# A change to a kernel

A Trainium2 kernel in Tile for eight cores. Each change is traced through the code before it is run; then its result is given, and at the end why.

## The inputs

From the reference program:

~~~python
kernel_name = 'mk_sandwich_d1_jaxref_r2_826f98'
_drawn_inputs = setup_float32
def setup_float32(seed: int=0):
    np.random.seed(seed)
    _w = jnp.asarray
    def _L0_attn_setup():
        import math
        import jax, jax.numpy as jnp
        import numpy as np
        N_HEAD = 16
        STEP_DIM = 4
        def _make_mask(T):
            m = jnp.tril(jnp.ones((T, T), dtype=jnp.float32))
            cols = jnp.arange(T)
            keep_col = cols % STEP_DIM != STEP_DIM - 1
            return m * keep_col[None, :].astype(jnp.float32)
        key = jax.random.key(0)
        ks = jax.random.split(key, 9)
        B, T, C = (2, 1024, 512)
        s = 1.0 / math.sqrt(C)
        return {'x': jax.random.normal(ks[0], (B, T, C), dtype=jnp.float32), 'Wq': jax.random.normal(ks[1], (C, C), dtype=jnp.float32) * s, 'bq': jnp.zeros((C,), dtype=jnp.float32), 'Wk': jax.random.normal(ks[2], (C, C), dtype=jnp.float32) * s, 'bk': jnp.zeros((C,), dtype=jnp.float32), 'Wv': jax.random.normal(ks[3], (C, C), dtype=jnp.float32) * s, 'bv': jnp.zeros((C,), dtype=jnp.float32), 'Wp': jax.random.normal(ks[4], (C, C), dtype=jnp.float32) * s, 'bp': jnp.zeros((C,), dtype=jnp.float32)}
    _L0_attn_in = _L0_attn_setup()
    def _L0_ffn_setup():
        import jax, jax.numpy as jnp
        import numpy as np
        NUM_OPS, B, T, D = (8, 8, 256, 512)
        key = jax.random.key(0)
        k1, k2, k3, k4 = jax.random.split(key, 4)
        x = jax.random.normal(k1, (B, T, D), dtype=jnp.float32)
        W = jax.random.normal(k2, (NUM_OPS, D, D), dtype=jnp.float32) * 0.02
        b = jnp.zeros((NUM_OPS, D), dtype=jnp.float32)
        logits = 0.001 * jax.random.normal(k3, (NUM_OPS,), dtype=jnp.float32)
        u = jax.random.uniform(k4, (NUM_OPS,), dtype=jnp.float32, minval=1e-06, maxval=1.0 - 1e-06)
        return {'x': x, 'W': W, 'b': b, 'logits': logits, 'u': u}
    _L0_ffn_in = _L0_ffn_setup()
    _d = {'L0_attn_x': _L0_attn_in['x'], 'L0_attn_Wq': _L0_attn_in['Wq'], 'L0_attn_bq': _L0_attn_in['bq'], 'L0_attn_Wk': _L0_attn_in['Wk'], 'L0_attn_bk': _L0_attn_in['bk'], 'L0_attn_Wv': _L0_attn_in['Wv'], 'L0_attn_bv': _L0_attn_in['bv'], 'L0_attn_Wp': _L0_attn_in['Wp'], 'L0_attn_bp': _L0_attn_in['bp'], 'L0_ffn_W': _L0_ffn_in['W'], 'L0_ffn_b': _L0_ffn_in['b'], 'L0_ffn_logits': _L0_ffn_in['logits'], 'L0_ffn_u': _L0_ffn_in['u']}
    _x0 = _d['L0_attn_x']
    _d['L0_attn_x'] = jax.random.normal(jax.random.fold_in(jax.random.key(0), 1), (4, 2048, 512), dtype=_x0.dtype)
    del _x0
    return _d
def setup_float32(seed=0):
    import zlib
    import numpy as np
    out = dict(_drawn_inputs(seed))
    spreads = {'L0_attn_bq': (0.0, 0.1),
     'L0_attn_bk': (0.0, 0.1),
     'L0_attn_bv': (0.0, 0.1),
     'L0_attn_bp': (0.0, 0.1),
     'L0_ffn_b': (0.0, 0.1)}
    factors = {}
    for name, (base, spread) in spreads.items():
        noise = np.random.default_rng([zlib.crc32(name.encode()), seed]).standard_normal(out[name].shape)
        drawn = base * np.exp(spread * noise) if base else spread * noise
        out[name] = jnp.asarray(drawn.astype(out[name].dtype))
    for name, factor in factors.items():
        out[name] = (out[name] * factor).astype(out[name].dtype)
    return out
def setup_inputs():
    return {k: jnp.asarray(v).astype(jnp.bfloat16) for k, v in setup_float32(0).items()}
~~~

## The kernel

This version passes the check below. Lines that stand in the diff are not repeated here, as marked.

~~~python
import numpy as np
import concourse.bass as bass
import concourse.tile as tile
from concourse import mybir
from concourse.libnrt import PhysicalAddress, get_dma_mask_from_physical, logical_to_physical_core_id
BF = mybir.dt.bfloat16
F32 = mybir.dt.float32
ACT = mybir.ActivationFunctionType
OP = mybir.AluOpType
PSUM = bass.MemoryType.PSUM
NCORE = 8
D = 512
NH = 16
HD = 32
NCH = 4
CU = 64
QC = 256
KC = 384
EPS = 1e-5
SCALE = 1.0 / float(np.sqrt(HD))
DIAG = [(0, 256), (84, 172), (168, 88)]
BAND = 88
NP = 8
# ... lines 24 to 40 stand in the diff
    for u in range(32):
        for r in range(4):
            out[4 * u + r, 64 * (r % 2) + 32 * (r // 2) + u] = 1.0
    return out
def kernel(tc, ins, outs):
    nc = tc.nc
# ... lines 47 to 53 stand in the diff
    def pool(name, bufs=1, space=None):
        cm = tc.tile_pool(name=name, bufs=bufs, space=space) if space else tc.tile_pool(name=name, bufs=bufs)
        p = cm.__enter__()
        ctx.append(cm)
        return p
    const = pool("const")
    big = pool("big")
    work = pool("work", 2)
    xpool = pool("xpool", 5)
    xnpool = pool("xnpool", 8)
    small = pool("small", 6)
    ppool = pool("ppool", NP)
    ps_s = pool("ps_s", 3, PSUM)
# ... lines 67 to 96 stand in the diff
        eng.dma_start(out=w_sb[n][:], in_=ins[f"L0_attn_W{n}"].rearrange("(a p) e -> p a e", p=128))
# ... lines 98 to 104 stand in the diff
    bkf = const.tile([128, 4], F32, name="bkf")
    bv = const.tile([128, D], BF, name="bv")
    bp = const.tile([128, D], BF, name="bp")
# ... lines 108 to 134 stand in the diff
    epst = const.tile([128, 1], F32, name="epst")
    nc.vector.memset(epst[:], EPS)
    lg = small.tile([1, 8], BF, name="lg")
    uu = small.tile([1, 8], BF, name="uu")
    nc.gpsimd.dma_start(out=lg[:], in_=ins["L0_ffn_logits"][:].unsqueeze(0))
    nc.gpsimd.dma_start(out=uu[:], in_=ins["L0_ffn_u"][:].unsqueeze(0))
    l1 = small.tile([1, 8], F32, name="l1")
    l2 = small.tile([1, 8], F32, name="l2")
    nc.scalar.activation(l1[:], uu[:], ACT.Ln)
    nc.scalar.activation(l2[:], l1[:], ACT.Ln, scale=-1.0)
    mx = small.tile([1, 1], F32, name="mx")
    nc.vector.reduce_max(mx[:], lg[:], axis=mybir.AxisListType.X)
    sh = small.tile([1, 8], F32, name="sh")
    nc.vector.tensor_scalar(sh[:], lg[:], mx[:], None, OP.subtract)
    ex = small.tile([1, 8], F32, name="ex")
    se = small.tile([1, 1], F32, name="se")
    nc.scalar.activation(ex[:], sh[:], ACT.Exp, accum_out=se[:])
    lse = small.tile([1, 1], F32, name="lse")
    nc.scalar.activation(lse[:], se[:], ACT.Ln)
    sc0 = small.tile([1, 8], F32, name="sc0")
    nc.vector.tensor_scalar(sc0[:], sh[:], lse[:], None, OP.subtract)
    score = small.tile([1, 8], F32, name="score")
    nc.vector.tensor_tensor(score[:], sc0[:], l2[:], OP.subtract)
    m8 = small.tile([1, 8], F32, name="m8")
    i8 = small.tile([1, 8], mybir.dt.uint32, name="i8")
    nc.vector.max_with_indices(m8[:], i8[:], score[:])
    i8i = small.tile([1, 8], mybir.dt.int32, name="i8i")
    nc.vector.tensor_copy(i8i[:], i8[:])
    _, vals = nc.values_load_multi_w_load_instructions(i8i[0:1, 0:1], engines=[mybir.EngineType.SP], min_val=0, max_val=7, skip_runtime_bounds_check_because="an index of the eight scores")
    idx = vals[0]
    w_f = const.tile([128, 4, D], BF, name="w_f")
    b_f = const.tile([128, D], BF, name="b_f")
    nc.sync.dma_start(out=w_f[:], in_=ins["L0_ffn_W"][bass.ds(idx, 1)].rearrange("o (a p) e -> p (o a) e", p=128))
    bfr = const.tile([1, D], BF, name="bfr")
    nc.vector.memset(b_f[:], 0.0)
    nc.sync.dma_start(out=bfr[:], in_=ins["L0_ffn_b"][bass.ds(idx, 1)])
    row0 = const.tile([128, 128], BF, name="row0")
    nc.vector.memset(row0[:], 0.0)
    nc.vector.memset(row0[0:1, :], 1.0)
    def center(w, row, brow, a):
        v = w[:, a] if a < 4 else brow[:]
        n = 128 if a < 4 else 1
        st = small.tile([128, 6], F32, name="st")
        mv = small.tile([128, 2], F32, name="mvc")
        nc.vector.bn_stats(st[0:n], v)
        nc.vector.bn_aggr(mv[0:n], st[0:n])
        nc.vector.tensor_scalar(v if a < 4 else row[0:1, :], v, mv[0:n, 0:1], None, OP.subtract)
    pow_c = const.tile([128, 4], F32, name="pow_c")
    nc.gpsimd.memset(pow_c[:], -0.5)
    def rstd_of(mv, n, on_act):
        r = small.tile([128, n], F32, name="rs%d" % n)
        if on_act:
            l = small.tile([128, n], F32, name="rl%d" % n)
            nc.scalar.activation(l[:], mv[:, :, 1], ACT.Ln, bias=epst[:])
            nc.scalar.activation(r[:], l[:], ACT.Exp, scale=-0.5)
        else:
            e = small.tile([128, n], F32, name="re%d" % n)
            nc.gpsimd.tensor_scalar(e[:], mv[:, :, 1], EPS, None, OP.add)
            nc.gpsimd.tensor_tensor(r[:], e[:], pow_c[:, 0:n], OP.pow)
        return r
    def stats(mv, i, v):
# ... lines 196 to 212 stand in the diff
            nc.gpsimd.memset(pd[1][i][k][:, :, 128 : DIAG[2][0]], 0.0)
    yT = [big.tile([128, 4, QC], BF, name=f"yT{c}") for c in range(NCH)]
    def copy_on(eng, dst, src):
        if eng == "act":
            nc.scalar.copy(dst, src)
        else:
            nc.vector.tensor_copy(dst, src)
    def transpose_to(xns, dests, ptile, engs):
        for i, xn in enumerate(xns):
            ptb = ptile[:].bitcast(BF)[:, D * i : D * i + D].rearrange("p (a r) -> p a r", a=4)
            for a in range(4):
                nc.tensor.transpose(ptb[:, a], xn[:, 128 * a : 128 * a + 128], ident[:])
        for i, ds in enumerate(dests):
            ptb = ptile[:].bitcast(BF)[:, D * i : D * i + D].rearrange("p (a r) -> p a r", a=4)
            for k, ((lo, n), dst) in enumerate(ds):
                src = ptb[:, :, lo : lo + n]
                if len(dst.shape) == 4:
                    src = src.rearrange("p a (s u) -> p a s u", s=dst.shape[2])
                copy_on(engs[(i + k) % len(engs)], dst, src)
    def mps_pro():
        t = ps_s.tile([128, 2, 512], F32, name="S")
        return t[:, 0]
    def mps_small():
        t = ps_m.tile([128, 512], F32, name="M")
# ... lines 237 to 250 stand in the diff
            self.part = ln_dests(b)[lo:hi]
            self.on_act, self.mps, self.engs = on_act, mps, engs
        def stats(self):
            n = len(self.part)
            self.mv = small.tile([128, n, 2], F32, name="mvx%d" % n)
            for i in range(n):
                stats(self.mv, i, self.part[i][0])
            self.rstd = rstd_of(self.mv, n, self.on_act)
        def norm(self):
            self.xns = []
            for i, (v, _) in enumerate(self.part):
                xn = xnpool.tile([128, D], BF, name="xn")
                nc.vector.tensor_scalar(xn[:], v, self.mv[:, i, 0:1], self.rstd[:, i : i + 1], OP.subtract, OP.mult)
                self.xns.append(xn)
        def turn(self):
            transpose_to(self.xns, [d for _, d in self.part], self.mps(), self.engs)
    def evict_bias(dst, src, bias, on_act):
        if on_act:
# ... lines 269 to 295 stand in the diff
        full = full[1:]
        while full:
            steps.append(full[:2])
            full = full[2:]
        return steps
    turn = [0, 0]
    def scores(c, g, step):
        st = [ps_s.tile([128, 2, 512], F32, name="S") for _ in range(2)]
        for i, (kc, j, q0) in enumerate(step):
# ... lines 305 to 311 stand in the diff
        if lo:
            t = 0 if step[0][1] == 1 else 1
            pts = pd[t][turn[t] % 2]
            turn[t] += 1
        else:
            pts = [ppool.tile([128, 2, 512], BF, name="P") for _ in range(2)]
        for k in range(2):
            nc.scalar.activation(pts[k][:, :, lo:hi], st[k][:, :, lo:hi], ACT.Exp, scale=SCALE)
        for k in range(2):
            for i, (kc, j, q0) in enumerate(step):
                if kc == c:
# ... lines 323 to 329 stand in the diff
        for i, (kc, j, q0) in enumerate(step):
# ... lines 331 to 337 stand in the diff
        rec = recs[:, 4 * c + g].rearrange("p (b h) -> p b h", b=2)
        nc.vector.reciprocal(rec, acc[:, :, :, HD])
        nc.vector.tensor_tensor(
            Y[c % 2][:, :, g].rearrange("p b (h d) -> p b h d", h=4), acc[:, :, :, 0:HD],
            rec.unsqueeze(3).to_broadcast([128, 2, 4, HD]), OP.mult)
    def turn_group(c, g, ptile):
        p2 = ptile[:, 0:QC].rearrange("p (b r) -> p b r", b=2)
        for b in range(2):
            nc.tensor.matmul(p2[:, b], Y[c % 2][:, b, g], perm[:], start=True, stop=True, skip_group_check=True)
        nc.vector.tensor_copy(
            yT[c][:, g].rearrange("p (z b u) -> p b z u", z=4, b=2), p2.rearrange("p b (z u) -> p b z u", z=4))
    def turn_y(c, b, ptile, eng="dve"):
        p4 = ptile.rearrange("p (g r) -> p g r", g=4)
        for g in range(4):
            nc.tensor.matmul(p4[:, g], Y[c % 2][:, b, g], perm[:], start=True, stop=True, skip_group_check=True)
        copy_on(
            eng, yT[c][:].rearrange("p g (z u) -> p g z u", z=4)[:, :, :, 32 * b : 32 * b + 32],
            p4.rearrange("p g (z u) -> p g z u", z=4))
    o_sb = x_own
    junk = work.tile([128, D], BF, name="junk")
    class Tail:
        def __init__(self, c, k, on_act):
            self.c, self.k, self.on_act = c, k, on_act
        def rest(self, v):
            mv = small.tile([128, 1, 2], F32, name="mvt")
            stats(mv, 0, v)
            return mv, rstd_of(mv, 1, self.on_act)
        def take(self, p):
            if not self.on_act:
                t = xpool.tile([128, D], F32, name="t")
                self.t = t[:]
                nc.vector.tensor_copy(self.t, p)
                _, self.rstd = self.rest(self.t)
                return
            self.t = p
            sq = small.tile([128, 1], F32, name="sq")
            r = small.tile([128, 1], F32, name="rl1")
            self.rstd = small.tile([128, 1], F32, name="rs1")
            nc.scalar.activation(junk[:], p, ACT.Square, accum_out=sq[:])
            nc.scalar.activation(r[:], sq[:], ACT.Ln, bias=epst[:], scale=1.0 / D)
            nc.scalar.activation(self.rstd[:], r[:], ACT.Exp, scale=-0.5)
        def proj(self):
            c, k = self.c, self.k
            y4 = yT[c][:].rearrange("p g (k e) -> p g k e", k=2)
            pp = mps_pro() if self.on_act else mps_small()
            nc.tensor.matmul(pp, row0[:], bp[:], start=True, stop=False)
            if self.on_act:
                self.pp = pp
                for g in range(3):
                    nc.tensor.matmul(pp, y4[:, g, k], w_sb["p"][:, g], start=False, stop=False)
                return
            for g in range(4):
                nc.tensor.matmul(pp, y4[:, g, k], w_sb["p"][:, g], start=False, stop=g == 3)
            self.take(pp)
        def proj_last(self):
            y4 = yT[self.c][:].rearrange("p g (k e) -> p g k e", k=2)
            nc.tensor.matmul(self.pp, y4[:, 3, self.k], w_sb["p"][:, 3], start=False, stop=True)
            self.take(self.pp)
        def add(self):
            self.x1 = x1 = xpool.tile([128, D], F32, name="x1")
            nc.vector.scalar_tensor_tensor(x1[:], self.t, self.rstd[:], x_own[self.c][:, self.k], OP.mult, OP.add)
            self.mv, self.rstd = self.rest(x1[:])
        def norm(self):
            self.xn = xn = xnpool.tile([128, D], BF, name="xn")
            nc.vector.tensor_scalar(xn[:], self.x1[:], self.mv[:, 0, 0:1], self.rstd[:], OP.subtract, OP.mult)
        def turn(self):
            self.xnT = work.tile([128, 4, 128], BF, name="xnT")
            transpose_to([self.xn], [[((0, 128), self.xnT[:])]], mps_pro() if self.on_act else mps_small(), ["act" if self.on_act else "dve"])
        def ffn(self):
            pf = mps_pro() if self.on_act else mps_small()
            nc.tensor.matmul(pf, row0[:], b_f[:], start=True, stop=False)
            for a in range(4):
                nc.tensor.matmul(pf, self.xnT[:, a], w_f[:, a], start=False, stop=a == 3)
            self.take(pf)
        def out(self):
# ... lines 413 to 419 stand in the diff
            for arm in tc.SwitchCoreId([mybir.EngineType.Pool], n=512):
                rank = arm.logical % 8
                base = arm.logical - rank
                node = arm.node_id_4
                dst = logical_to_physical_core_id(base, node, trn_type="TRN2")
                pa = PhysicalAddress.from_phys(dst)
                if rank != 0:
                    m = get_dma_mask_from_physical(arm.pa.phys, dst)
                    for s in range(2):
                        cc.remote_dma(
                            recv[c][rank // 2, :, rank % 2, s, lo:hi],
                            o_sb[c][64 * s : 64 * s + 64, ks].rearrange("p k d -> p (k d)"),
                            remote_sem=sem, pid=pa.pnc, routing_id=pa.rid, dma_engine_mask=m,
                        )
        def receive(c, ks=slice(0, 2), sem=None):
            sem = cc.sems[c if sem is None else sem]
            lo, hi = ks.start * D, ks.stop * D
            for arm in tc.SwitchCoreId([mybir.EngineType.Pool], n=512):
                rank = arm.logical % 8
                base = arm.logical - rank
                node = arm.node_id_4
                dst = logical_to_physical_core_id(base, node, trn_type="TRN2")
                if rank == 0:
                    cc.wait_entry_barrier(synchronizes=[])
                    total = 0
                    for r in range(1, NCORE):
                        src = logical_to_physical_core_id(base + r, node, trn_type="TRN2")
                        total += 2 * get_dma_mask_from_physical(src, dst).bit_count()
                    cc.wait_inc(sem, total, acquire=[recv[c][:, :, :, :, lo:hi]])
        def store(c, ks=slice(0, 2), own=True):
            lo, hi = ks.start * D, ks.stop * D
            if own:
                for s in range(2):
                    nc.sync.dma_start(
                        out=recv[c][0, :, 0, s, lo:hi], in_=o_sb[c][64 * s : 64 * s + 64, ks].rearrange("p k d -> p (k d)"))
                return
            for arm in tc.SwitchCoreId([mybir.EngineType.SP], n=512):
                if arm.logical % 8:
                    continue
                if hi - lo == 2 * D:
                    nc.sync.dma_start(
                        out=out_v[c].rearrange("b u h s e -> b (u h s e)"),
                        in_=recv[c][:, :, :, :, :].rearrange("b u h s e -> b (u h s e)"))
                else:
                    for b in range(2):
# ... lines 465 to 476 stand in the diff
            return lambda: center(w_sb["p"], bp, bpr, a)
# ... lines 478 to 485 stand in the diff
                send(c)
                store(c)
            return f
        def RV(c):
            def f():
                receive(c)
                store(c, own=False)
            return f
        def TG(g):
# ... lines 495 to 569 stand in the diff
        E = mybir.EngineType
        with tc.manual_schedule(engines={E.PE, E.Activation}):
            warm_at = [mps_small()]
            def keep_warm(n):
                for _ in range(n):
                    nc.tensor.matmul(warm_at[0], row0[:], bp[:], start=True, stop=True, skip_group_check=True)
            keep_warm(20)
            R0[0].stats()
            for i in range(4):
                if i < 3:
                    R0[i + 1].stats()
# ... lines 581 to 596 stand in the diff
                    if not pending:
                        return
                    c, g, step, pts, q, first, last = pending.pop(0)
                    if first:
                        q["acc"] = ps_pv.tile([128, 2, 4, HD + 1], F32, name="acc")
                    values(g, step, pts, q["acc"], first, last)
# ... lines 603 to 608 stand in the diff
                    q = {}
                    for i, step in enumerate(steps):
                        rounds.append((c, g, step, q, i == 0, i == len(steps) - 1))
                for r, (c_, g, step, q, first, last) in enumerate(rounds):
                    pts = scores(c, g, step)
                    pending.append((c, g, step, pts, q, first, last))
                    n = len(pending) - LAG
                    if n > 0 and not (pending[0][5] and len(pending) < LAG + 2):
                        flush(min(n, 2))
                    for f in beside[c][r]:
                        f()
            flush(len(pending) - 1)
            for k in range(2):
                T[3][k].proj()
            flush(1)
            warm_at[0] = mps_pro()
            keep_warm(2)
            turn_group(3, 3, mps_small())
            for k in range(2):
                T[3][k].proj_last()
            RV(2)()
            keep_warm(8)
            for k in range(2):
                T[3][k].add()
            for k in range(2):
                T[3][k].norm()
                T[3][k].turn()
                keep_warm(3)
            for k in range(2):
                T[3][k].ffn()
            for k in range(2):
                T[3][k].out()
                send(3, slice(k, k + 1), 3 + k)
                store(3, slice(k, k + 1))
            for k in range(2):
                receive(3, slice(k, k + 1), 3 + k)
                store(3, slice(k, k + 1), own=False)
    for cm in reversed(ctx):
        cm.__exit__(None, None, None)
~~~

## The check

Each version is built for the chip and then run in the instruction-level simulator with its race detector on. The run must end, and the outputs must be finite and agree with the reference within bounds. A version can fail by a data race, a semaphore race, a deadlock, NaN or inf, wrong values, a read of memory that it has not written, or a refusal by the build. The simulator fills memory that was never written with NaN and refuses most reads of bytes that still belong to an earlier tile. Tile gives a tile its slot at its first write; tiles of one tag take their slots in the order in which the code first writes them, while other ready work may be reordered; a deadlock over slots is found when the kernel is built.

## Change 1, to the kernel above

~~~diff
--- before.py
+++ after.py
@@ -24,17 +24,21 @@
 LAG = 2
 def input_shard_spec():
     return {"L0_attn_x": (("core_a", "core_b"), None, None)}
+def _key_time(p, i, key):
+    j, w = divmod(key, 128)
+    own = w // 64 == i
+    u, r = divmod(64 * j + w % 64, 3)
+    return 8 * u + 4 * (p if own else 1 - p) + r
 def _mask_table():
-    out = np.zeros((2, 128, 3, BAND), np.float32)
+    out = np.zeros((2, 128, 2, 3, BAND), np.float32)
     for p in range(2):
-        for j in range(3):
-            for k in range(128):
-                key = 128 * j + k
-                u, s = divmod(key, 6)
-                t_key = 8 * u + (4 * (1 - p) + s if s < 3 else 4 * p + s - 3)
-                for q in range(BAND):
-                    uq, r = divmod(DIAG[j][0] + q, 4)
-                    out[p, k, j, q] = float(t_key <= 8 * uq + 4 * p + r)
+        for i in range(2):
+            for j in range(3):
+                for k in range(128):
+                    t_key = _key_time(p, i, 128 * j + k)
+                    for q in range(BAND):
+                        uq, r = divmod(DIAG[j][0] + q, 4)
+                        out[p, k, i, j, q] = float(t_key <= 8 * uq + 4 * p + r)
     return out
 def _row_order():
     out = np.zeros((128, 128), np.float32)
@@ -47,7 +51,7 @@
     x, out = ins["L0_attn_x"], outs[0]
     pid = nc.partition_id()
     par = pid % 2
-    mask_dram = nc.inline_tensor(_mask_table().reshape(2, 128, 3 * BAND), name="causal_masks")
+    mask_dram = nc.inline_tensor(_mask_table().reshape(2, 128, 6 * BAND), name="causal_masks")
     perm_dram = nc.inline_tensor(_row_order(), name="row_order")
     ident_dram = nc.inline_tensor(np.eye(128, dtype=np.float32), name="ident128")
     ctx = []
@@ -67,30 +71,13 @@
     ps_pv = pool("ps_pv", 1, PSUM)
     ps_m = pool("ps_m", 1, PSUM)
     xo_d = x[0].rearrange("(c u h s k) d -> h c s u (k d)", c=NCH, u=CU, h=2, s=2, k=2)
-    xe_d = x[0].rearrange("(c u h r) d -> h c r u d", c=NCH, u=CU, h=2, r=4)
-    x_own, x_o01, x_o2 = [], [], []
-    for c in range(NCH):
-        x_own.append(big.tile([128, 2, D], BF, name=f"x_own{c}"))
-        x_o01.append(big.tile([128, D], BF, name=f"x_o01_{c}"))
-        if c % 2 == 0:
-            x_o2.append(big.tile([128, D], BF, name=f"x_o2_{c // 2}"))
+    x_own = [big.tile([128, 2, D], BF, name=f"x_own{c}") for c in range(NCH)]
     def load_own(c, eng):
         for s in range(2):
             eng.dma_start(
                 out=x_own[c][64 * s : 64 * s + 64].rearrange("p k d -> p (k d)"),
                 in_=xo_d[bass.ds(par, 1), c, s].rearrange("o u e -> (o u) e"),
             )
-    def load_o01(c, eng):
-        for s in range(2):
-            eng.dma_start(
-                out=x_o01[c][64 * s : 64 * s + 64],
-                in_=xe_d[bass.ds(1 - par, 1), c, s].rearrange("o u e -> (o u) e"),
-            )
-    def load_o2(c, eng):
-        eng.dma_start(
-            out=x_o2[c // 2][64 * (c % 2) : 64 * (c % 2) + 64],
-            in_=xe_d[bass.ds(1 - par, 1), c, 2].rearrange("o u e -> (o u) e"),
-        )
     w_sb = {}
     def load_w(n, eng):
         w_sb[n] = const.tile([128, 4, D], BF, name=f"w_{n}")
@@ -98,7 +85,7 @@
     ident_f = const.tile([128, 128], F32, name="ident_f")
     ident = const.tile([128, 128], BF, name="ident")
     perm = const.tile([128, 128], BF, name="perm")
-    masks = const.tile([128, 3, BAND], BF, name="masks")
+    masks = const.tile([128, 2, 3, BAND], BF, name="masks")
     bq = const.tile([128, 4], BF, name="bq")
     bk = const.tile([128, 4], BF, name="bk")
     bqf = const.tile([128, 4], F32, name="bqf")
@@ -108,27 +95,21 @@
     bpr = const.tile([1, D], BF, name="bpr")
     nc.vector.memset(bp[:], 0.0)
     load_own(0, nc.sync)
-    load_o01(0, nc.scalar)
-    load_o2(0, nc.scalar)
-    load_o2(1, nc.sync)
+    load_own(1, nc.scalar)
     nc.gpsimd.dma_start(out=ident[:], in_=ident_dram[:, :])
     nc.scalar.preload_act_table_set("natural_log_exp_and_others")
     load_w("k", nc.sync)
     with nc.allow_non_contiguous_dma("bias columns"):
         nc.sync.dma_start(out=bk[:], in_=ins["L0_attn_bk"].rearrange("(a p) -> p a", p=128))
+        load_w("v", nc.sync)
+        nc.sync.dma_start(out=bv[:], in_=ins["L0_attn_bv"][:].partition_broadcast(128))
         load_w("q", nc.sync)
         nc.sync.dma_start(out=bq[:], in_=ins["L0_attn_bq"].rearrange("(a p) -> p a", p=128))
-    load_own(1, nc.sync)
-    load_o01(1, nc.sync)
-    load_w("v", nc.sync)
-    nc.sync.dma_start(out=bv[:], in_=ins["L0_attn_bv"][:].partition_broadcast(128))
-    nc.gpsimd.dma_start(out=masks[:].rearrange("p j q -> p (j q)"), in_=mask_dram[bass.ds(par, 1)].rearrange("o p e -> (o p) e"))
+    nc.gpsimd.dma_start(out=masks[:].rearrange("p i j q -> p (i j q)"), in_=mask_dram[bass.ds(par, 1)].rearrange("o p e -> (o p) e"))
     nc.sync.dma_start(out=bpr[:], in_=ins["L0_attn_bp"][:].unsqueeze(0))
     nc.gpsimd.dma_start(out=perm[:], in_=perm_dram[:, :])
     for c in (2, 3):
         load_own(c, nc.sync)
-        load_o01(c, nc.sync)
-        load_o2(c, nc.sync)
     load_w("p", nc.sync)
     nc.vector.tensor_copy(bkf[:], bk[:])
     nc.vector.tensor_copy(bqf[:], bq[:])
@@ -196,17 +177,27 @@
         st = small.tile([128, 6], F32, name="st")
         nc.vector.bn_stats(st[:], v)
         nc.vector.bn_aggr(mv[:, i], st[:])
-    xTk = [big.tile([128, 4, KC], BF, name=f"xTk{c}") for c in range(NCH)]
-    xTd = [big.tile([128, 4, CU], BF, name=f"xTd{c}") for c in range(NCH)]
-    QT = [[big.tile([128, QC], BF, name=f"QT{c}_{g}") for g in range(4)] for c in range(NCH)]
-    KT = [[big.tile([128, KC], BF, name=f"KT{c}_{g}") for g in range(4)] for c in range(NCH)]
-    V = [[big.tile([128, NH, HD + 1], BF, name=f"V{c}_{j}") for j in range(3)] for c in range(NCH)]
+    NB = NCH // 2
+    xTo = [big.tile([128, 4, 2, 3 * CU], BF, name=f"xTo{b}") for b in range(NB)]
+    xTd = [big.tile([128, 4, 2, CU], BF, name=f"xTd{b}") for b in range(NB)]
+    QTB = [[big.tile([128, 2 * QC], BF, name=f"QT{b}_{g}") for g in range(4)] for b in range(NB)]
+    KTB = [big.tile([128, 2 * 1600], BF, name=f"KT{b}") for b in range(NB)]
+    VB = [big.tile([128, 2, 3, NH, HD + 1], BF, name=f"V{b}") for b in range(NB)]
+    yT = [big.tile([128, 4, QC], BF, name=f"yT{c}") for c in range(NCH)]
+    def KT(c, g, j):
+        o = 1536 * (c % 2) + 128 * (3 * g + j)
+        return KTB[c // 2][:, o : o + 128]
+    def own_keys(b, i):
+        return KTB[b][:, 1536 * i : 1536 * i + 1536].rearrange("p (t h w) -> p t h w", h=2, w=64)
+    def QT(c, g):
+        return QTB[c // 2][g][:, QC * (c % 2) : QC * (c % 2) + QC]
+    def V(c, j):
+        return VB[c // 2][:, c % 2, j]
     Y = [big.tile([128, 2, 4, 4 * HD], BF, name=f"Y{c % 2}") for c in range(2)]
     pd = [[[big.tile([128, 2, 512], BF, name=f"pd{t}_{i}_{k}") for k in range(2)] for i in range(2)] for t in range(2)]
     recs = big.tile([128, 16, 8], F32, name="recs")
-    for c in range(NCH):
-        for j in range(3):
-            nc.gpsimd.memset(V[c][j][:, :, HD : HD + 1], 1.0)
+    for b in range(NB):
+        nc.gpsimd.memset(VB[b][:, :, :, :, HD : HD + 1], 1.0)
     for i in range(2):
         for k in range(2):
             nc.gpsimd.memset(pd[0][i][k][:, :, 0 : DIAG[1][0]], 0.0)
@@ -237,14 +228,10 @@
         return t[:]
     def ln_dests(b):
         jobs = []
-        for c in (2 * b, 2 * b + 1):
-            kv = xTk[c][:].rearrange("p a (u s) -> p a s u", s=6)
-            jobs.append((x_own[c][:, 0], [((0, 64), kv[:, :, 3]), ((64, 64), kv[:, :, 5])]))
-            jobs.append((x_own[c][:, 1], [((0, 64), kv[:, :, 4]), ((64, 64), xTd[c][:])]))
-            jobs.append((x_o01[c][:], [((0, 128), kv[:, :, 0:2])]))
-            if c % 2 == 0:
-                kv2 = xTk[c + 1][:].rearrange("p a (u s) -> p a s u", s=6)
-                jobs.append((x_o2[b][:], [((0, 64), kv[:, :, 2]), ((64, 64), kv2[:, :, 2])]))
+        for i in range(2):
+            kv = xTo[b][:, :, i].rearrange("p a (u r) -> p a r u", r=3)
+            jobs.append((x_own[2 * b + i][:, 0], [((0, 128), kv[:, :, 0:3:2])]))
+            jobs.append((x_own[2 * b + i][:, 1], [((0, 64), kv[:, :, 1]), ((64, 64), xTd[b][:, :, i])]))
         return jobs
     class Rows:
         def __init__(self, b, lo, hi, on_act, mps, engs):
@@ -269,27 +256,34 @@
             nc.scalar.activation(dst, src, ACT.Identity, bias=bias)
         else:
             nc.vector.tensor_scalar(dst, src, bias, None, OP.add)
-    def keys_of(c, g, mps, on_act=False):
+    def keys_of(b, g, mps, on_act=False):
         cols = slice(128 * g, 128 * g + 128)
         pk = mps()
         for a in range(4):
-            nc.tensor.matmul(pk[:, 0:KC], w_sb["k"][:, a, cols], xTk[c][:, a], start=a == 0, stop=a == 3)
-        evict_bias(KT[c][g][:], pk[:, 0:KC], bkf[:, g : g + 1], on_act)
-    def queries_of(c, g, mps, on_act=False):
-        xk6 = xTk[c][:].rearrange("p a (u s) -> p a u s", s=6)
+            nc.tensor.matmul(pk[:, 0:KC], w_sb["k"][:, a, cols], xTo[b][:, a].rearrange("p i k -> p (i k)"), start=a == 0, stop=a == 3)
+        dst = KTB[b][:].rearrange("p (i x) -> p i x", i=2)[:, :, 384 * g : 384 * g + 384]
+        evict_bias(
+            dst.rearrange("p i (j h w) -> p i j h w", h=2, w=64)[:, :, :, 0],
+            pk[:, 0:KC].rearrange("p (i j w) -> p i j w", i=2, w=64), bkf[:, g : g + 1], on_act)
+    def queries_of(b, g, mps, on_act=False):
         cols = slice(128 * g, 128 * g + 128)
         pq = mps()
-        pq4 = pq[:, 0:QC].rearrange("p (u r) -> p u r", r=4)
+        pq4 = pq.rearrange("p (u r) -> p u r", r=4)
         for a in range(4):
-            nc.tensor.matmul(pq4[:, :, 0:3], w_sb["q"][:, a, cols], xk6[:, a, :, 3:6], start=a == 0, stop=a == 3, skip_group_check=True)
-            nc.tensor.matmul(pq4[:, :, 3], w_sb["q"][:, a, cols], xTd[c][:, a], start=False, stop=a == 3, skip_group_check=True)
-        evict_bias(QT[c][g][:], pq[:, 0:QC], bqf[:, g : g + 1], on_act)
-    def vals_of(c, j, mps):
+            nc.tensor.matmul(pq4[:, :, 0:3], w_sb["q"][:, a, cols], xTo[b][:, a].rearrange("p i (u r) -> p (i u) r", r=3), start=a == 0, stop=a == 3, skip_group_check=True)
+            nc.tensor.matmul(pq4[:, :, 3], w_sb["q"][:, a, cols], xTd[b][:, a].rearrange("p i u -> p (i u)"), start=False, stop=a == 3, skip_group_check=True)
+        evict_bias(QTB[b][g][:], pq, bqf[:, g : g + 1], on_act)
+    def vals_of(b, j, mps):
         pv = mps()
         for a in range(4):
-            nc.tensor.matmul(pv[:, 0:D], xTk[c][:, a, 128 * j : 128 * j + 128], w_sb["v"][:, a], start=a == 0, stop=a == 3)
-        nc.vector.tensor_tensor(
-            V[c][j][:, :, 0:HD], pv[:, 0:D].rearrange("p (h d) -> p h d", h=NH), bv[:].rearrange("p (h d) -> p h d", h=NH), OP.add)
+            for i in range(2):
+                nc.tensor.matmul(
+                    pv[64 * i : 64 * i + 64, 0:D], xTo[b][:, a, i, 64 * j : 64 * j + 64], w_sb["v"][:, a],
+                    start=a == 0, stop=a == 3, skip_group_check=True)
+        for i in range(2):
+            rows = slice(64 * i, 64 * i + 64)
+            nc.vector.tensor_tensor(
+                VB[b][rows, i, j, :, 0:HD], pv[rows, 0:D].rearrange("p (h d) -> p h d", h=NH), bv[rows].rearrange("p (h d) -> p h d", h=NH), OP.add)
     def quad_steps(c):
         full = [(kc, j, 0) for kc in range(c) for j in range(3)]
         steps = [[(c, 1, DIAG[1][0]), (c, 0, 0)], [(c, 2, DIAG[2][0])] + full[:1]]
@@ -305,7 +299,7 @@
             for h in range(4):
                 rows = slice(32 * h, 32 * h + 32)
                 nc.tensor.matmul(
-                    st[h // 2][:, h % 2, QC * i + q0 : QC * i + QC], KT[kc][g][rows, 128 * j : 128 * j + 128], QT[c][g][rows, q0:QC],
+                    st[h // 2][:, h % 2, QC * i + q0 : QC * i + QC], KT(kc, g, j)[rows], QT(c, g)[rows, q0:QC],
                     start=True, stop=True, skip_group_check=True,
                 )
         lo, hi = step[0][2], QC * len(step)
@@ -323,7 +317,7 @@
                     o = QC * i + q0
                     nc.gpsimd.tensor_tensor(
                         pts[k][:, :, o : o + BAND], pts[k][:, :, o : o + BAND],
-                        masks[:, j].unsqueeze(1).to_broadcast([128, 2, BAND]), OP.mult,
+                        masks[:, c % 2, j].unsqueeze(1).to_broadcast([128, 2, BAND]), OP.mult,
                     )
         return pts
     def values(g, step, pts, acc, first, last):
@@ -331,7 +325,7 @@
             for h in range(4):
                 for b in range(q0 // 128, 2):
                     nc.tensor.matmul(
-                        acc[:, b, h], pts[h // 2][:, h % 2, QC * i + 128 * b : QC * i + 128 * b + 128], V[kc][j][:, 4 * g + h],
+                        acc[:, b, h], pts[h // 2][:, h % 2, QC * i + 128 * b : QC * i + 128 * b + 128], V(kc, j)[:, 4 * g + h],
                         start=first and i == 0 and h == 0 and b == 0, stop=last and i == len(step) - 1, skip_group_check=True,
                     )
     def normalise(c, g, acc):
@@ -413,7 +407,26 @@
             nc.vector.scalar_tensor_tensor(o_sb[self.c][:, self.k], self.t, self.rstd[:], self.x1[:], OP.mult, OP.add)
     recv = [nc.dram_tensor(f"recv{c}", [NCORE // 2, CU, 2, 2, 2 * D], BF) for c in range(NCH)]
     out_v = out.rearrange("b (c u h s k) d -> c b u h s (k d)", c=NCH, u=CU, h=2, s=2, k=2)
-    with tc.collective(replica_groups=[list(range(8))], shared_outs=[r[:, :, :, :, :] for r in recv], sems=NCH + 1) as cc:
+    with tc.collective(replica_groups=[list(range(8))], shared_outs=[r[:, :, :, :, :] for r in recv] + [t[:] for t in KTB + VB], sems=NCH + 1 + NCH) as cc:
+        def kv_sem(b, i):
+            return cc.sems[NCH + 1 + 2 * b + i]
+        def send_kv(b):
+            for arm in tc.SwitchCoreId([mybir.EngineType.Pool], n=512):
+                rank = arm.logical % 8
+                dst = logical_to_physical_core_id(arm.logical - rank + (rank ^ 1), arm.node_id_4, trn_type="TRN2")
+                pa = PhysicalAddress.from_phys(dst)
+                m = get_dma_mask_from_physical(arm.pa.phys, dst)
+                for i in range(2):
+                    k = own_keys(b, i)
+                    mine, there = slice(64 * i, 64 * i + 64), slice(64 - 64 * i, 128 - 64 * i)
+                    for to, fr in ((k[:, :, 1 - i], k[:, :, i]), (VB[b][there, i], VB[b][mine, i])):
+                        cc.remote_dma(to, fr, remote_sem=kv_sem(b, i), pid=pa.pnc, routing_id=pa.rid, dma_engine_mask=m)
+        def wait_kv(b, i):
+            for arm in tc.SwitchCoreId([mybir.EngineType.Pool], n=512):
+                rank = arm.logical % 8
+                src = logical_to_physical_core_id(arm.logical - rank + (rank ^ 1), arm.node_id_4, trn_type="TRN2")
+                cc.wait_entry_barrier(synchronizes=[])
+                cc.wait_inc(kv_sem(b, i), 2 * get_dma_mask_from_physical(src, arm.pa.phys).bit_count(), acquire=[KTB[b][:], VB[b][:]])
         def send(c, ks=slice(0, 2), sem=None):
             sem = cc.sems[c if sem is None else sem]
             lo, hi = ks.start * D, ks.stop * D
@@ -465,12 +478,12 @@
                         nc.sync.dma_start(
                             out=out_v[c][2 * b : 2 * b + 2, :, :, :, lo:hi].rearrange("b u h s e -> b (u h s) e"),
                             in_=recv[c][2 * b : 2 * b + 2, :, :, :, lo:hi].rearrange("b u h s e -> b (u h s) e"))
-        def K(c, g):
-            return lambda: keys_of(c, g, mps_small if c > 1 or g > 1 and c else mps_pro, c < 2)
-        def Q(c, g):
-            return lambda: queries_of(c, g, mps_small if c > 1 or g > 1 and c else mps_pro)
-        def VV(c, j):
-            return lambda: vals_of(c, j, mps_small if c > 1 else mps_pro)
+        def K(b, g):
+            return lambda: keys_of(b, g, mps_small if b else mps_pro, b == 0)
+        def Q(b, g):
+            return lambda: queries_of(b, g, mps_small if b else mps_pro, True)
+        def VV(b, j):
+            return lambda: vals_of(b, j, mps_small if b else mps_pro)
         def YT(c, b):
             return lambda: turn_y(c, b, mps_small())
         def CW(a):
@@ -478,8 +491,7 @@
         def CF(a):
             return lambda: center(w_f, b_f, bfr, a)
         R0 = [Rows(0, i, i + 1, True, mps_pro, ["act"]) for i in range(4)]
-        R0b = [Rows(0, i, i + 1, True, mps_pro, ["dve", "act"]) for i in range(4, 7)]
-        R1 = [Rows(1, lo, hi, False, mps_small, ["dve", "act"]) for lo, hi in ((0, 2), (2, 4), (4, 6), (6, 7))]
+        R1 = [Rows(1, lo, lo + 2, False, mps_small, ["dve", "act"]) for lo in (0, 2)]
         T = [[Tail(c, k, c == 3) for k in range(2)] for c in range(NCH)]
         def SD(c):
             def f():
@@ -495,75 +507,75 @@
             return lambda: turn_group(3, g, mps_small())
         beside = {
             0: [
-                [K(0, 1), Q(0, 1)],
-                [R0b[0].turn, R0b[1].turn, R0b[2].turn],
-                [K(0, 2), Q(0, 2), VV(1, 1)],
-                [K(0, 3), Q(0, 3)],
-                [VV(1, 0), VV(1, 2)],
-                [K(1, 0), Q(1, 0), R1[0].stats],
-                [K(1, 1), R1[1].stats, R1[0].norm],
-                [Q(1, 1), R1[1].norm],
+                [Q(0, 1), R1[0].stats],
+                [R1[0].norm],
+                [Q(0, 2), R1[1].stats],
+                [Q(0, 3), R1[1].norm],
+                [R1[0].turn],
+                [R1[1].turn],
+                [K(1, 0)],
+                [K(1, 1)],
             ],
             1: [
-                [K(1, 2), R1[2].stats],
-                [Q(1, 2), R1[3].stats],
-                [R1[0].turn, R1[2].norm],
-                [K(1, 3), R1[3].norm],
-                [R1[1].turn],
-                [Q(1, 3), CW(0)],
-                [R1[2].turn, CW(1)],
-                [YT(0, 0), CW(2)],
-                [R1[3].turn, CW(3)],
-                [K(2, 0), CW(4)],
-                [Q(2, 0), CF(0)],
-                [YT(0, 1), CF(1)],
+                [K(1, 2), CW(0)],
+                [K(1, 3), CW(1)],
+                [VV(1, 0), CW(2)],
+                [VV(1, 1), CW(3)],
+                [VV(1, 2), CW(4), lambda: send_kv(1)],
+                [YT(0, 0), CF(0)],
+                [Q(1, 0), CF(1)],
+                [Q(1, 1), CF(2)],
+                [YT(0, 1), CF(3)],
+                [Q(1, 2), CF(4)],
+                [T[0][0].proj],
+                [Q(1, 3), T[0][0].add],
             ],
             2: [
-                [VV(2, 1), CF(2)],
-                [VV(2, 0), CF(3)],
-                [VV(2, 2), K(2, 1), CF(4)],
-                [Q(2, 1)],
-                [T[0][0].proj],
-                [T[0][1].proj, T[0][0].add],
-                [K(2, 2), T[0][1].add, T[0][0].norm],
-                [Q(2, 2), T[0][1].norm],
+                [T[0][1].proj, T[0][0].norm],
+                [T[0][1].add],
+                [T[0][1].norm],
+                [],
+                [T[0][0].turn],
                 [YT(1, 0)],
-                [T[0][0].turn],
-                [K(2, 3)],
                 [T[0][0].ffn],
-                [Q(2, 3), T[0][0].out],
+                [YT(1, 1), T[0][0].out],
                 [T[0][1].turn],
-                [YT(1, 1)],
-                [T[0][1].ffn],
-                [T[1][0].proj, T[0][1].out, SD(0)],
-                [K(3, 0), T[1][0].add],
-                [Q(3, 0), T[1][0].norm],
-                [T[1][1].proj],
+                [T[1][0].proj],
+                [T[0][1].ffn, T[1][0].add],
+                [T[1][1].proj, T[0][1].out, SD(0), T[1][0].norm],
+                [T[1][1].add],
+                [T[1][1].norm],
+                [T[1][0].turn],
+                [T[1][1].turn],
+                [T[1][0].ffn],
+                [T[1][1].ffn, T[1][0].out],
+                [T[1][1].out, SD(1)],
+                [],
             ],
             3: [
-                [VV(3, 1), T[1][1].add],
-                [VV(3, 0), T[1][1].norm],
-                [VV(3, 2)],
-                [K(3, 1)],
-                [Q(3, 1)],
-                [T[1][0].turn],
+                [],
+                [],
+                [RV(0)],
+                [],
+                [],
+                [],
                 [YT(2, 0)],
                 [YT(2, 1)],
-                [T[1][0].ffn],
-                [K(3, 2), T[1][0].out],
-                [Q(3, 2), RV(0)],
                 [T[2][0].proj],
                 [T[2][1].proj, T[2][0].add],
-                [T[1][1].turn, T[2][1].add, T[2][0].norm],
-                [K(3, 3), T[2][1].norm],
-                [T[1][1].ffn],
-                [Q(3, 3), T[1][1].out, SD(1)],
+                [T[2][0].norm, T[2][1].add, RV(1)],
+                [T[2][1].norm],
+                [],
+                [],
                 [T[2][0].turn],
                 [T[2][1].turn],
                 [T[2][0].ffn],
-                [T[2][1].ffn, T[2][0].out, RV(1)],
+                [T[2][1].ffn, T[2][0].out],
                 [TG(0), T[2][1].out, SD(2)],
                 [TG(1)],
+                [],
+                [],
+                [],
                 [TG(2)],
             ],
         }
@@ -581,16 +593,13 @@
                 R0[i].norm()
                 R0[i].turn()
                 keep_warm(3)
-            nc.vector.tensor_copy(bkf[:], bk[:])
-            nc.vector.tensor_copy(bqf[:], bq[:])
-            K(0, 0)()
+            for g in range(4):
+                K(0, g)()
+            for j in range(3):
+                VV(0, j)()
+            send_kv(0)
             Q(0, 0)()
-            for i in range(3):
-                R0b[i].stats()
-            for i in range(3):
-                R0b[i].norm()
-            for j in (1, 0, 2):
-                VV(0, j)()
+            wait_kv(0, 0)
             pending = []
             def flush(n):
                 for _ in range(n):
@@ -603,6 +612,8 @@
                     if last:
                         normalise(c, g, q["acc"])
             for c in range(NCH):
+                if c:
+                    wait_kv(c // 2, c % 2)
                 rounds = []
                 for g in range(4):
                     steps = quad_steps(c)
~~~

### Trace

1. Hunks in order.
 - Masks become `[2,128,2,3,88]`, indexed by parity, chunk half i and tile j.
 - The `x_o01`/`x_o2` loads go. `load_own(1)` moves to the scalar queue.
 - The `v` weights and `bv` load earlier.
 - `xTk`, `KT` and `V` become per-pair `xTo`, `KTB` (3200 columns) and `VB`. A second `yT` line appears.
 - `ln_dests`, `keys_of`, `queries_of` and `vals_of` handle two chunks per call.
 - `KTB` and `VB` join `shared_outs`, and semaphores go from 5 to 9.
 - `send_kv` and `wait_kv` are new. The `beside` table and the opening are rewritten, with two bias copies removed.

2. Bias copies: `nc.vector.tensor_copy(bkf[:], bk[:])` and its `bqf` twin still stand after `load_w("p", nc.sync)`, so both tiles are written before the first eviction. The removed pair was a repeat.

3. Rows. `x_own` partition 64s+u with k holds r = 2s+k.
 - Job k=0 sends its two halves to `kv[:, :, 0:3:2]`, that is r=0 and r=2. The destination has four dims, so `src` is split with s=2.
 - Job k=1 sends r=1 to `kv[:, :, 1]` and r=3 to `xTd`.
 - `R0` has four items for four jobs and `R1` takes 0:2 and 2:4. All columns of `xTo` and `xTd` are written.

4. Does `keys_of` write the half that `send_kv` reads when i=1? It indexes h=0 for both.
 - `KTB[b][:].rearrange("p (i x) -> p i x", i=2)` has x=1600, so i=1, g=0, j=0 writes 1600..1663.
 - `own_keys(b, 1)` starts at 1536, and its h=1 at t=0 is 1600..1663.
 - For g=3, j=2 the write is 1600+1152+256 = 3008..3071, the end of the i=1 block.
 - For i=0 the write is at 0..63, h=0.
 The odd 1600 is exactly the 64-column shift, so own keys sit at h=i. Columns 3072..3199 are never written, and no `KT` slice reaches them.

5. The partner's half: `(k[:, :, 1 - i], k[:, :, i])` puts the partner's h=i into local h=1-i. V goes from partitions 64i to 64-64i, with the ones column. `_key_time` calls a key own when `w // 64 == i`, and uses 64j + w%64 split by 3, the column order of `xTo`. Keys and values agree per row. Tile 1 starts at u=21 (query 84), tile 2 at u=42 (168). Tile 0 ends at u=21 and tile 1 at u=42, so bands ending at 88 and 172 suffice. The third band ends at 256. The mask values hold.

6. PSUM written bits in `vals_of`: two groups, i=0 on partitions 0-63 and i=1 on 64-127, both use `start=a == 0` in one bank. The Trainium skill (PSUM) states that a starting matmul clears the bank only over the quadrants it writes, and that groups in different quadrants are independent. The i=1 start leaves the i=0 sum alone. The evicting add has `pv`, `bv` and output at the same start partition, with one PSUM input.

7. `queries_of`: at a=0 the first matmul starts and fills r=0..2 of 128 groups, 384 columns. The second, `start=False`, meets clear bits at r=3 and overwrites. Later trips add. The total is 512 columns, one bank. `QT(c, g)` takes 256 of the 512 evicted columns. `keys_of` uses 384.

8. Semaphores: `kv_sem` gives indices 5, 6, 7, 8 of 9, and `cc.sems[0..4]` stay with the row sends. Each is raised by two remote DMAs from one partner, and the wait is 2 times the mask's bit count. No two increments share a semaphore across i or b.

9. Can a remote write meet a local one? Evictions write h=i and the partner h=1-i; the V adds write partitions 64i.., the partner the other 64. The exception is `nc.gpsimd.memset(VB[b][:, :, :, :, HD : HD + 1], 1.0)`, which covers both halves. It is traced before `tc.collective`, and `VB` is in `shared_outs`, so a peer's write falls behind this core's readiness. How readiness is built is not printed. The passing code has the same shape: remote writes into `recv` with no explicit wait in `send`.

10. Reads before arrival. `wait_kv(0, 0)` precedes chunk 0, whose steps use kc=0 only. `if c: wait_kv(c // 2, c % 2)` gives (0,1), (1,0), (1,1) before chunks 1, 2 and 3. `acquire=[KTB[b][:], VB[b][:]]` places later matmul reads behind the wait. The (0,0) acquire names bytes the i=1 transfer may still be writing, but nothing reads them before (0,1).

11. Sources complete before sending? The opening runs K(0,0..3) and VV(0,0..2), then `send_kv(0)`. For pair 1: turns in chunk 0 rounds 4 and 5, K(1,0) and K(1,1) in rounds 6 and 7, K(1,2) and K(1,3) in chunk 1 rounds 0 and 1, VV in rounds 2..4, with `send_kv(1)` after VV(1,2). Q(1,3) lands in chunk 1 round 11, before chunk 2 needs it.

12. Cross-core cycle? `send_kv(1)` on either core needs only the pair-0 exchange. Rank 0's `RV(0)` acquires `recv[0]`, behind `store(0)`, behind chunk-2 tail work, behind `wait_kv(1, 0)`, which itself follows `send_kv(1)` through its acquire of `KTB[1]`. So Pool cannot sit in `RV(0)` while a peer still lacks its keys. The other ranks need nothing more from rank 0. No cycle.

13. Table lengths: steps per group are 2, 3, 5, 6, so 8, 12, 20, 24 rounds; the lists have 8, 12, 20 and 24 entries. YT(0,0) at chunk 1 round 5 follows the lagged normalise; CW(4) at round 4 precedes the first proj at round 10; CF(4) precedes every ffn. `out` overwrites `x_own` only after its rows were normalised and added. For tag `rs1` with six slots, the seventh tail allocation follows the first's reader by several rounds.

14. The second `yT`: the added block creates `yT0..3`, and the old line after the `pd` memsets creates them again under the same tags in a one-slot pool. The first set is never written, so it takes no slot, and every use sees the later set. That leaves a dead name.

15. Space: `KTB` costs 12800 bytes against 12288, V is equal, and six 1 KiB input tiles go, so the total falls. The memset's 2, 3, 16 dims step evenly by 33 elements and fold into one.

16. Forecast: no certain fault appears. The riskiest new access is the partner's write into `KTB`/`VB`, closed by the distinct `kv_sem` waits with their `acquire`, and at the start by `shared_outs`. What remains is the builder's unseen handling of SBUF tiles as shared outputs. A pass is expected.

Verdict before the run: it passes the check (chance of passing: 73 in 100).

### Result

The version was refused by the build.

~~~text
AssertionError: expected contiguous dims after the partition dim: ap=[[3200, 128], [128, 12], [1, 64]]
~~~

## Trying a fix

The build names a pattern of 128 partitions at row step 3200, then 12 blocks at step 128 of 64 adjacent elements. KTB rows hold 2 * 1600 = 3200 elements; own_keys views 1536 of them as t=12, h=2, w=64, so k[:, :, 1 - i] and k[:, :, i] keep 64 of every 128 columns. Both reach cc.remote_dma through the added line `for to, fr in`, and a gap follows each run. The VB pair is one run of 3 * 16 * 33 = 1584 elements. A repair must give each remote transfer one run per partition and count every transfer. Sending the 12 blocks singly keeps the 128 adjacent columns that KT hands to the score matmul, where moving the halves apart would give that operand two runs. wait_kv then owes 12 + 1 = 13 transfers.

~~~diff
--- before.py
+++ after.py
@@ -420,5 +420,5 @@
                     k = own_keys(b, i)
                     mine, there = slice(64 * i, 64 * i + 64), slice(64 - 64 * i, 128 - 64 * i)
-                    for to, fr in ((k[:, :, 1 - i], k[:, :, i]), (VB[b][there, i], VB[b][mine, i])):
+                    for to, fr in [(k[:, t, 1 - i], k[:, t, i]) for t in range(12)] + [(VB[b][there, i], VB[b][mine, i])]:
                         cc.remote_dma(to, fr, remote_sem=kv_sem(b, i), pid=pa.pnc, routing_id=pa.rid, dma_engine_mask=m)
         def wait_kv(b, i):
@@ -427,5 +427,5 @@
                 src = logical_to_physical_core_id(arm.logical - rank + (rank ^ 1), arm.node_id_4, trn_type="TRN2")
                 cc.wait_entry_barrier(synchronizes=[])
-                cc.wait_inc(kv_sem(b, i), 2 * get_dma_mask_from_physical(src, arm.pa.phys).bit_count(), acquire=[KTB[b][:], VB[b][:]])
+                cc.wait_inc(kv_sem(b, i), 13 * get_dma_mask_from_physical(src, arm.pa.phys).bit_count(), acquire=[KTB[b][:], VB[b][:]])
         def send(c, ks=slice(0, 2), sem=None):
             sem = cc.sems[c if sem is None else sem]
~~~

Each key transfer becomes 128 partitions of 64 adjacent elements, and the value transfer is already one run, so the assertion should hold for all of them. Thirteen transfers per (b, i) match the factor 13; even with 16 mask bits the count is 208. SBUF and PSUM use do not change. The remaining risk is a second fault that the refusal hid: the ordering of peer writes into shared SBUF tiles, or a limit on the larger number of remote transfers. Chance of passing: 64 in 100.

The patched version passed the check.

The run confirms that the build accepts single 64-column slices and that thirteen transfers agree with the factor 13; nothing was run on a chip. The patch cures the fault for the check. It gives up the one-transfer form of the keys: each `(b, i)` now issues 13 remote transfers instead of 2. The two edited lines passed together; neither was tested alone.

## Why change 1 failed

The deciding rule comes from the message alone: dims after the partition dim must be contiguous. Before the change `send` kept to it: `recv[c]` ends in a slice of its last dim, and `o_sb` is sliced on k and flattened by `rearrange("p k d -> p (k d)")`. Adjacent runs of 64 would need a step of 64 between them. The message does not say whether the source or the destination met the assertion; both were stepped.

On a chip. The build refuses this version, so no program exists and nothing reaches a chip.

The trace in hindsight. Step 5 is where the fault was passed over, though what it states of the slices is true. It quoted `(k[:, :, 1 - i], k[:, :, i])` and checked only which half goes where, not whether `cc.remote_dma` takes a stepped operand. Step 4 had the layout in hand (h=1 of t=0 at 1600..1663), from which the step between runs follows. The printed `send` offered a contrast, since its operands flatten to one run per partition. That made the new form untried.

Step 12 treats `RV(0)` as a place where Pool can sit; by default `cc.wait_inc` executes nothing and holds no engine, and later accesses of the acquired buffers wait. Step 9 leaned on `recv` having the same shape in the passing code, which does not settle SBUF shared outputs; the patched version still lists `KTB` and `VB` there and passes. Step 16 named the builder's handling of those as the remaining doubt, not the stride, and its forecast of a pass was wrong.

To carry over. When a change sends an SBUF slice by `cc.remote_dma`, write out the [step, count] pairs of both operands and check that the dims after the partition dim form one contiguous run.
